# A change to a kernel

A Trainium2 kernel in raw Bass. Each change is traced through the code before it is run; then its result is given, and at the end why.

## The inputs

From the reference program:

~~~python
kernel_name = 'mk_cond_resid_d1_seqx_r2_b7dd5e'
_drawn_inputs = setup_inputs
def setup_inputs(seed: int=0):
    np.random.seed(seed)
    _w = jnp.asarray
    def _rec_inputs():
        import jax
        import jax.numpy as jnp
        _rk = jax.random.key(seed)
        x = -0.000125 + 0.9999 * jax.random.normal(jax.random.fold_in(_rk, 1), (32, 128, 2048), jnp.float32)
        _lenS = 128 - jax.random.randint(jax.random.fold_in(_rk, 7), (32,), 0, max(1, 128 // 4) + 1, jnp.int32)
        _lenS2 = 128 - jax.random.randint(jax.random.fold_in(_rk, 8), (32,), 0, max(1, 128 // 4) + 1, jnp.int32)
        itok_B_6_15 = jax.random.randint(jax.random.fold_in(_rk, 11), (32,), 6, 16, jnp.int32)
        return (x, itok_B_6_15)
    x, itok_B_6_15 = _rec_inputs()
    def _L0_cond_setup():
        import jax, jax.numpy as jnp
        import numpy as np
        B, S, D_IN, D_OUT = (4, 1024, 2048, 2048)
        RANK, MAX_LORAS = (16, 32)
        key = jax.random.key(seed)
        ks = jax.random.split(key, 6)
        x = jax.random.normal(ks[0], (B, S, D_IN), dtype=jnp.float32)
        adapter_ids = jax.random.randint(ks[1], (B,), 0, MAX_LORAS)
        base_weight = jax.random.normal(ks[2], (D_OUT, D_IN), dtype=jnp.float32) * D_IN ** (-0.5)
        base_bias = jax.random.normal(ks[3], (D_OUT,), dtype=jnp.float32) * 0.01
        lora_A_w = jax.random.normal(ks[4], (MAX_LORAS, RANK, D_IN), dtype=jnp.float32) * D_IN ** (-0.5)
        lora_B_w = jax.random.normal(ks[5], (MAX_LORAS, D_OUT, RANK), dtype=jnp.float32) * RANK ** (-0.5)
        return {'x': x, 'adapter_ids': adapter_ids, 'base_weight': base_weight, 'base_bias': base_bias, 'lora_A_w': lora_A_w, 'lora_B_w': lora_B_w}
    _L0_cond_all = _L0_cond_setup()
    _L0_cond_in = {k: v for k, v in _L0_cond_all.items() if k in ('base_weight', 'base_bias', 'lora_A_w', 'lora_B_w')}
    del _L0_cond_all
    return {'x': x, 'itok_B_6_15': itok_B_6_15, 'L0_cond_base_weight': _L0_cond_in['base_weight'], 'L0_cond_base_bias': _L0_cond_in['base_bias'], 'L0_cond_lora_A_w': _L0_cond_in['lora_A_w'], 'L0_cond_lora_B_w': _L0_cond_in['lora_B_w']}
def setup_inputs(seed=0):
    import zlib
    import numpy as np
    out = dict(_drawn_inputs(seed))
    spreads = {}
    factors = {'L0_cond_base_bias': 8.0}
    for name, (base, spread) in spreads.items():
        noise = np.random.default_rng([zlib.crc32(name.encode()), seed]).standard_normal(out[name].shape)
        drawn = base * np.exp(spread * noise) if base else spread * noise
        out[name] = jnp.asarray(drawn.astype(out[name].dtype))
    for name, factor in factors.items():
        out[name] = (out[name] * factor).astype(out[name].dtype)
    return out
~~~

## The kernel

This version passes the check below. Parts that the changes do not touch are left out, as marked.

~~~python
from collections import namedtuple
from contextlib import ExitStack
import numpy as np
import concourse.bass as bass
from concourse import mybir
from concourse.alu_op_type import AluOpType as ALU
P = 128
SEQS = 32
ROWS = 128
D_IN = 2048
D_OUT = 2048
RANK = 16
ADAPTERS = 32
CHUNKS = D_IN // P
KC = CHUNKS // 2
HALF = D_OUT // 2
BANK = 512
TILES = SEQS // 2
PAIRS = TILES // 2
PEELED = PAIRS - 2
SLOTS = 12
AHEAD = SLOTS - KC
AC = 2 * RANK
A_AT = (0, AC + HALF)
WIDE = AC + HALF + AC
BANKS_A = 3
COLS_A = (HALF + AC) // BANKS_A
H_BANK = (0, BANKS_A - 1)
H_AT = (0, COLS_A - AC)
DMA = 16
P1, P2, P6, P5, P4, P7, P3 = PHASES = range(7)
# ... lines 32 to 51 stand in the diff
    at = tile.j + d
    i, j = tile.i + at // 2, at % 2
    if isinstance(i, int) and not 0 <= i < PAIRS:
        return Tile(tile.ph + i // PAIRS, i % PAIRS, j)
    return Tile(tile.ph, i, j)
def row(tile):
    return 2 * tile.i + tile.j
def place(tile):
    return TILES * tile.ph + row(tile)
def nth(tile, phases):
    return TILES * phases.index(tile.ph) + row(tile)
def is_first(tile):
# ... lines 64 to 71 stand in the diff
def loads_before(ph):
    n = [0] * BUFFERS
    for q in range(ph):
        n[0] += PAIRS
        n[1] += PAIRS
# ... lines 77 to 84 stand in the diff
                    for b in at[j]:
                        n[b] += PAIRS
    return n
def stores_before(ph):
    n = [0] * BUFFERS
# ... lines 90 to 95 stand in the diff
                for b in OUT_AT[q][j]:
                    n[b] += PAIRS
    return n
LOADS = [loads_before(ph) for ph in range(len(PHASES) + 1)]
STORES = [stores_before(ph) for ph in range(len(PHASES) + 1)]
def pieces(ph, j):
    if ph not in H_PHASES:
        return [(o, 0, BANK, o * BANK) for o in range(2)]
    found, out = [], 0
    for o in range(BANKS_A):
        low = AC if (j == 0 and o == 0) else 0
# ... lines 107 to 110 left out
def slot(ph, k):
    return (KC * ph + k) % SLOTS
def slot_runs(ph):
# ... lines 114 to 120 stand in the diff
    with ctx:
        slab_at = (nc.sbuf_base + 31) // 32 * 32
# ... lines 123 to 125 left out
        def at(name, shape, dt, offset=None):
            o = spot[0] if offset is None else offset
            if offset is None:
                spot[0] += 4 * int(np.prod(shape[1:]))
                assert spot[0] <= slab_at + SLAB, spot[0] - slab_at - SLAB
            return nc.alloc_sbuf_tensor_at(name, shape, dt, offset=o)
        w_hi = at("w_hi", [P, SLOTS, WIDE], f32r)
        w_raw_at = spot[0]
        w_lo = at("w_lo", [P, SLOTS, HALF], f32r)
        w_raw = at("w_raw", [P, SLOTS, HALF], f32, offset=w_raw_at)
        x_hi = at("x_hi", [P, 2, KC, ROWS], f32r)
# ... lines 137 to 153 stand in the diff
            return ctx.enter_context(nc.semaphore(name))
        ids_in = sem("ids_in")
        first_in = [[sem(f"first_in{j}_{g}") for g in range(4)] for j in range(2)]
        pool_in = [sem(f"pool_in{b}") for b in range(BUFFERS)]
        pool_out = [sem(f"pool_out{b}") for b in range(BUFFERS)]
# ... lines 159 to 167 stand in the diff
        first_lo = sem("first_lo")
        x_summed = sem("x_summed")
# ... lines 170 to 172 left out
        w_lo_done = sem("w_lo_done")
        w_summed = sem("w_summed")
# ... lines 175 to 186 stand in the diff
        h_hi_done = sem("h_hi_done")
        h_cols_ready = sem("h_cols_ready")
        h_turned = sem("h_turned")
        h_ready = sem("h_ready")
        chunk_used = sem("chunk_used")
# ... lines 192 to 197 stand in the diff
        def x_count(tile):
            return place(tile) - 1
        def used_up(ph, k):
            return (TILES * ph + TILES - 1) * (KC - AHEAD) + k + 1
        def seq_of(tile, rows):
            return rows * TILES + row(tile)
        def h_at(tile):
            return (seq_of(tile, 1 if tile.ph in (P4, P7) else 0)) * RANK
        def whole_of(tile):
# ... lines 207 to 241 stand in the diff
                if not (isinstance(n, int) and n < 2):
                    sp.wait_ge(a_ready, n - 1)
                if tile.ph == P4:
                    sp.dma_start(a_raw[:, tile.j], aT[bass.ds(adapter, 1)]).then_inc(a_in[tile.j], DMA)
                else:
                    half = 1 if tile.ph == P2 else 0
# ... lines 248 to 272 stand in the diff
                    return
# ... lines 274 to 282 stand in the diff
                         P5: [x[bass.ds(TILES + t, 1), :, HALF:], x[bass.ds(t, 1), :, HALF:]],
                         P4: [x[bass.ds(TILES + t, 1), :, 0:HALF]],
                         P7: [u4[0, bass.ds(t, 1)]],
# ... lines 286 to 291 left out
            def store(tile):
                ph, i, j = tile
                if ph not in (P2, P5, P7, P3):
                    return
                t = row(tile)
                sp.wait_ge(acc_read, place(tile) + 1)
                wheres = {P2: [out[bass.ds(t, 1), :, 0:HALF]],
                          P5: [u4[0, bass.ds(t, 1)], u4[1, bass.ds(t, 1)]],
                          P7: [out[bass.ds(TILES + t, 1), :, HALF:]],
                          P3: [out[bass.ds(t, 1), :, HALF:]]}[ph]
                for b, where in zip(OUT_AT[ph][j], wheres):
                    sp.dma_start(where, pool[:, b]).then_inc(pool_out[b], DMA)
                if ph == P7:
                    sp.dma_start(out[bass.ds(TILES + t, 1), :, 0:HALF],
                                 keep[:, bass.ds(t * HALF, HALF)]).then_inc(keep_out, DMA)
# ... lines 307 to 328 left out
            def prep_load(i):
                for b, (half, k) in zip(PREP_AT, ((0, 0), (1, 0), (1, KC), (0, KC))):
                    if not (isinstance(i, int) and i == 0):
                        sp.wait_ge(pool_out[b], DMA * i)
                    sp.dma_start(pool[:, b], wT[half, bass.ds(k + i, 1)]).then_inc(pool_in[b], DMA)
            def prep_store(i):
                sp.wait_ge(w_summed, 4 * i + 4)
                for b, which in zip(PREP_AT, (1, 3, 0, 2)):
                    sp.dma_start(w_sums[which, bass.ds(i, 1)], pool[:, b]).then_inc(pool_out[b], DMA)
            def step(tile):
                ph, i, j = tile
                one, two = after(tile, 1), after(tile, 2)
                if two.ph < len(PHASES):
# ... lines 342 to 361 stand in the diff
            sp.dma_start(ids_sb[:], ids).then_inc(ids_in, DMA)
            first_group(0, 0)
            load_w(P1, 0)
            sp.wait_ge(ids_in, DMA)
# ... lines 366 to 394 left out
        def _(act):
# ... lines 396 to 403 left out
            def w_high(ph, k):
                s = slot(ph, k)
                act.wait_ge(w_in[s], DMA * ((KC * ph + k) // SLOTS + 1))
                nc.scalar.activation(w_hi[:, s, AC:AC + HALF], w_raw[:, s], COPY).then_inc(w_hi_done, 1)
            def a_high(tile):
# ... lines 409 to 412 left out
                else:
                    act.wait_ge(a_in[j], DMA * (PAIRS * H_PHASES.index(ph) + i + 1))
                if not (isinstance(n, int) and n < 2):
                    act.wait_ge(summed, place(tile) - 1)
                runs = slot_runs(ph)
# ... lines 418 to 461 stand in the diff
                    if one.ph in H_PHASES:
# ... lines 463 to 476 stand in the diff
                s = slice(2 * g, 2 * g + 2)
                nc.scalar.activation(x_hi[:, j, s], x_raw(j)[:, s], COPY).then_inc(first_hi, 1)
# ... lines 479 to 484 left out
            for g in range(1, 4):
# ... lines 486 to 488 left out
                w_high(P1, 2 * g + 1)
            for ph in PHASES:
                for i in range(PAIRS):
# ... lines 492 to 498 stand in the diff
            def x_low(tile):
                j = tile.j
                dve.wait_ge(x_hi_done, x_count(tile))
                nc.vector.tensor_tensor(x_lo[:, j], x_raw(j), x_hi[:, j], ALU.subtract).then_inc(x_lo_done, 1)
            def w_low(ph, k):
                s = slot(ph, k)
                dve.wait_ge(w_hi_done, KC * ph + k + 1)
                nc.vector.tensor_tensor(w_lo[:, s], w_raw[:, s], w_hi[:, s, AC:AC + HALF],
                                        ALU.subtract).then_inc(w_lo_done, 1)
            def a_low(tile):
                ph, i, j = tile
                dve.wait_ge(a_hi_done, nth(tile, H_PHASES) + 1)
                hi = A_AT[j]
                for s, k, m in slot_runs(ph):
# ... lines 513 to 540 stand in the diff
                n = TILES * H_ENDS.index(tile.ph) + row(tile)
                dve.wait_ge(summed, place(tile) + 1)
                dve.wait_ge(acc_read, TILES * (P1 if tile.ph == P2 else P5) + row(tile) + 1)
                nc.vector.tensor_tensor(h_sum[:], h_of(tile.j), h_part[:, bass.ds(row(tile) * AC, AC)],
                                        ALU.add).then_inc(h_paired, 1)
                dve.wait_ge(h_paired, n + 1)
                nc.vector.tensor_tensor(h_keep[:, bass.ds(h_at(tile), RANK)], h_sum[:, 0:RANK], h_sum[:, RANK:AC],
                                        ALU.add).then_inc(h_summed, 1)
# ... lines 549 to 563 stand in the diff
                dve.wait_ge(*whole_of(tile))
                if ph in ADD_PHASES:
                    dve.wait_ge(out_added, nth(tile, ADD_PHASES) + 1)
                if ph in (P7, P3):
                    b = OUT_AT[ph][j][0]
                    dve.wait_ge(pool_in[b], DMA * (LOADS[ph][b] + i + 1))
                if ph in (P1, P5):
                    nc.vector.tensor_copy(h_part[:, bass.ds(t * AC, AC)], h_of(j))
                if ph in H_PHASES:
                    parts = [(acc[j][:, o, low:low + n], first, n) for o, low, n, first in pieces(ph, j)]
# ... lines 574 to 584 stand in the diff
                            did = nc.vector.tensor_tensor(rows, sums, rows, ALU.add)
# ... lines 586 to 616 stand in the diff
                nc.vector.tensor_tensor(x_lo[:, j, s], x_raw(j)[:, s], x_hi[:, j, s],
                                        ALU.subtract).then_inc(first_lo, 1)
# ... lines 619 to 629 left out
            for ph in PHASES:
                for i in range(PAIRS):
# ... lines 632 to 638 stand in the diff
            def prep(i):
                b11, b12, b22, b21 = PREP_AT
                for b in PREP_AT:
                    gp.wait_ge(pool_in[b], DMA * (i + 1))
                for n, (to, one, two) in enumerate(((b11, b12, b11), (b12, b22, b12), (b22, b22, b11),
                                                    (b21, b21, b22))):
                    if n:
# ... lines 646 to 660 stand in the diff
                gp.wait_ge(acc_read, TILES * (P1 if ph == P2 else P6) + row(tile) + 1)
                for b in OUT_AT[ph][j]:
                    gp.wait_ge(pool_in[b], DMA * (LOADS[ph][b] + i + 1))
                    to = kept if ph == P4 else pool[:, b]
                    did = nc.gpsimd.tensor_tensor(to, pool[:, b], kept, ALU.add)
                did.then_inc(out_added, 1)
            def take_a(tile):
                j = tile.j
                gp.wait_ge(a_in[j], DMA * (PAIRS * H_PHASES.index(P4) + tile.i + 1))
                nc.gpsimd.tensor_tensor(a_raw[:, j, 0:KC], a_raw[:, j, KC:], a_raw[:, j, 0:KC],
# ... lines 671 to 697 stand in the diff
                    for j in range(2):
                        step(Tile(ph, i, j))
        @block.tensor
        def _(pe):
            def with_hi(ph, j, k, part):
                xs = (x_hi, x_lo)[part][:, j, k]
                s = slot(ph, k)
                if ph in H_PHASES:
                    base = (0, AC)[j]
                    for o in range(BANKS_A):
                        mm = nc.tensor.matmul(acc[j][:, o, 0:COLS_A], xs,
# ... lines 709 to 711 left out
                else:
                    for o in range(2):
                        mm = nc.tensor.matmul(acc[j][:, o], xs, w_hi[:, s, AC + o * BANK:AC + (o + 1) * BANK],
                                              start=(k == 0 and part == 0), stop=False)
                return mm
            def with_lo(ph, j, k):
                end = k == KC - 1
                for o, low, n, first in pieces(ph, j):
                    mm = nc.tensor.matmul(acc[j][:, o, low:low + n], x_hi[:, j, k],
                                          w_lo[:, slot(ph, k), first:first + n], start=False,
                                          stop=end and ph not in LORA_PHASES,
                                          skip_group_check=end and ph in H_PHASES and o == H_BANK[j])
                return mm
            def chunk(tile, k):
                ph, _, j = tile
                pe.wait_ge(w_hi_done, KC * ph + k + 1)
                with_hi(ph, j, k, 0)
                with_hi(ph, j, k, 1)
                pe.wait_ge(w_lo_done, KC * ph + k + 1)
                mm = with_lo(ph, j, k)
                if k < KC - AHEAD:
                    mm.then_inc(chunk_used, 1)
                if k == KC - 1:
                    mm.then_inc(summed, 1)
            def turn(tile):
                n = nth(tile, LORA_PHASES)
# ... lines 738 to 753 stand in the diff
            def begin(tile):
                ph, i, j = tile
                pe.wait_ge(x_lo_done, x_count(tile))
                pe.wait_ge(acc_read, place(tile) - 1)
                if ph in H_PHASES:
                    pe.wait_ge(a_ready, nth(tile, H_PHASES) + 1)
            def whole(tile):
                back = after(tile, -1)
# ... lines 762 to 786 left out
def kernel(x, itok_B_6_15, L0_cond_base_weight, L0_cond_base_bias, L0_cond_lora_A_w, L0_cond_lora_B_w):
    import concourse.bacc as bacc
    from concourse.bass_utils import run_bass_kernel_spmd
    def laid(a):
        return np.ascontiguousarray(a)
# ... lines 792 to 794 left out
    b = np.asarray(L0_cond_lora_B_w)
    arrays = {
# ... lines 797 to 803 stand in the diff
    }
    nc = bacc.Bacc("TRN2", target_bir_lowering=False, num_devices=1, dynamic_dma_scratch_size=1024)
# ... lines 806 to 813 stand in the diff
~~~

## The check

Each version is built for the chip and then run in the instruction-level simulator with its race detector on. The run must end, and the outputs must be finite and agree with the reference within bounds. A version can fail by a data race, a semaphore race, a deadlock, NaN or inf, wrong values, a read of memory that it has not written, or a refusal by the build. The simulator fills memory that was never written with NaN and refuses most reads of bytes that still belong to an earlier tile.

## Change 1, to the kernel above

~~~diff
--- before.py
+++ after.py
@@ -32,20 +32,19 @@
 H_PHASES = (P1, P2, P5, P4)
 LORA_PHASES = (P2, P4, P7, P3)
 H_ENDS = (P2, P4)
-SUM_PHASES = (P6, P5, P7, P3)
+SUM_PHASES = (P6, P7, P3)
 ADD_PHASES = (P2, P5, P4)
-MAIN = {P1: (0, 0), P2: (0, 1), P6: (1, 0), P5: (1, 0), P4: (1, 1), P7: (0, 0), P3: (0, 1)}
-MORE = {P6: ((ALU.add, (1, 1)), (ALU.subtract, (0, 0))),
-        P5: ((ALU.add, (1, 1)),),
-        P7: ((ALU.subtract, (1, 0)),),
-        P3: ((ALU.subtract, (1, 0)), (ALU.subtract, (1, 1)), (ALU.add, (0, 0)))}
-MORE_AT = {P6: ((4, 5), (4, 5)), P5: ((6,), (6,)), P7: ((3,), (5,)), P3: ((3, 5, 6), (3, 5, 6))}
+S1, S2 = 0, 1
+MAIN = {P1: (0, 0), P2: (0, 1), P6: (1, 0), P5: S1, P4: (1, 1), P7: (0, 0), P3: (0, 1)}
+MORE = {P6: ((1, 1), (0, 0)), P7: ((1, 0),), P3: (S2,)}
+MORE_AT = {P6: ((2, 4), (3, 5)), P7: ((3,), (5,)), P3: ((3,), (5,))}
 OUT_AT = {P2: ((6,), (2,)), P5: ((2, 3), (4, 5)), P4: ((2,), (4,)), P7: ((2,), (4,)), P3: ((2,), (4,))}
-B2_AT = 6
-BIAS2_AT = 2
+B_AT = 6
 PREP_AT = (2, 3, 4, 5)
 BUFFERS = 7
-SUMS_ON_VECTOR = False
+PIECES = (None,) + tuple((half, q) for half in range(2) for q in range(4))
+PIECE_IN = {P1: range(5), P6: range(5, 9)}
+COLS_B = 3 * RANK + 2
 TURN_AFTER, LORA_AFTER = 1, 2
 Tile = namedtuple("Tile", "ph i j")
 def after(tile, d):
@@ -64,8 +63,6 @@
     return isinstance(tile.i, int) and tile.i == 0 and tile.j == 0
 def is_last(tile):
     return isinstance(tile.i, int) and tile.i == PAIRS - 1 and tile.j == 1
-BIAS_LOAD = {Tile(P1, 1, 0): P2, Tile(P6, 1, 0): P4, Tile(P5, 1, 0): P7}
-BIAS_MAKE = {Tile(P1, 2, 0): P2, Tile(P6, 2, 0): P4, Tile(P7, 0, 0): P7}
 def sums_by(tile):
     before = TILES * sum(len(MORE[ph]) for ph in SUM_PHASES if ph < tile.ph)
     return before + len(MORE.get(tile.ph, ())) * (row(tile) if tile.ph in SUM_PHASES else 0)
@@ -77,8 +74,7 @@
         if q == P1:
             for b in PREP_AT:
                 n[b] += PAIRS
-        if q == P4:
-            n[B2_AT] += TILES
+        n[B_AT] += len(PIECE_IN.get(q, ()))
         for at in (MORE_AT.get(q), OUT_AT.get(q)):
             if at:
                 for j in range(2):
@@ -90,6 +86,9 @@
     for q in range(ph):
         if q == P1:
             for b in PREP_AT:
+                n[b] += PAIRS
+        if q == P6:
+            for b in (0, 1, 2, 3):
                 n[b] += PAIRS
         if q in (P2, P5, P7, P3):
             for j in range(2):
@@ -114,7 +113,10 @@
     first = slot(ph, 0)
     n = min(KC, SLOTS - first)
     return [(first, 0, n)] + ([(0, n, KC - n)] if n < KC else [])
-def lora_kernel(nc, xT, x, wT, bias, aT, bT, ids, w_sums, u4, out):
+def piece_at(tile):
+    n = tile.i - 1
+    return PIECE_IN[tile.ph][n] if tile.ph in PIECE_IN and 0 <= n < len(PIECE_IN[tile.ph]) else None
+def lora_kernel(nc, xT, x, wT, bias, aT, bT, ids, w_sums, s_sums, u4, bias_rows, b_stacks, out):
     f32, f32r = mybir.dt.float32, mybir.dt.float32r
     COPY = mybir.ActivationFunctionType.Copy
     ctx = ExitStack()
@@ -137,17 +139,16 @@
         x_lo = at("x_lo", [P, 2, KC, ROWS], f32r)
         pool = at("pool", [P, BUFFERS, HALF], f32)
         keep = at("keep", [P, TILES * HALF], f32)
-        b_raw = at("b_raw", [P, HALF], f32)
-        b_stack = at("b_stack", [P, HALF], f32r)
+        b_stack = at("b_stack", [P, 2, HALF], f32r)
         a_raw = at("a_raw", [P, 2, CHUNKS, RANK], f32)
         h_part = at("h_part", [P, TILES * AC], f32)
         h_keep = at("h_keep", [P, SEQS * RANK], f32)
         h_sum = at("h_sum", [P, AC], f32)
-        h_cols = at("h_cols", [P, 2, AC + AC], f32r)
+        h_cols = at("h_cols", [P, AC + AC], f32r)
         h_stack = at("h_stack", [P, ROWS], f32r)
         eye = at("eye", [P, P], f32r)
         ids_sb = at("ids_sb", [1, SEQS], mybir.dt.int32)
-        eye_raw = b_raw[:, 0:P]
+        eye_raw = pool[:, B_AT, 0:P]
         acc = [ctx.enter_context(nc.psum_tensor(f"acc{j}", [P, BANKS_A, BANK], f32)) for j in range(2)]
         turned = ctx.enter_context(nc.psum_tensor("turned", [P, BANK], f32))
         def sem(name):
@@ -159,9 +160,7 @@
         keep_out = sem("keep_out")
         w_in = [sem(f"w_in{s}") for s in range(SLOTS)]
         a_in = [sem(f"a_in{j}") for j in range(2)]
-        b_in = sem("b_in")
-        bias_in = sem("bias_in")
-        bias2_in = sem("bias2_in")
+        b_in = [sem(f"b_in{j}") for j in range(2)]
         eye_filled = sem("eye_filled")
         ready = sem("ready")
         first_hi = sem("first_hi")
@@ -175,12 +174,10 @@
         a_taken = sem("a_taken")
         a_hi_done = sem("a_hi_done")
         a_ready = sem("a_ready")
-        b_taken = sem("b_taken")
-        b_hi_done = sem("b_hi_done")
-        b_ready = sem("b_ready")
-        bias_taken = sem("bias_taken")
-        bias_hi_done = sem("bias_hi_done")
-        bias_ready = sem("bias_ready")
+        piece_hi_done = sem("piece_hi_done")
+        piece_split = sem("piece_split")
+        piece_out = sem("piece_out")
+        bias_spread = sem("bias_spread")
         out_added = sem("out_added")
         h_paired = sem("h_paired")
         h_summed = sem("h_summed")
@@ -192,6 +189,7 @@
         summed = sem("summed")
         lora_done = sem("lora_done")
         acc_read = sem("acc_read")
+        p7_kept = sem("p7_kept")
         block = ctx.enter_context(nc.Block())
         def x_raw(j):
             return pool[:, j].rearrange("p (k r) -> p k r", k=KC)
@@ -207,35 +205,44 @@
             if tile.ph in LORA_PHASES:
                 return lora_done, nth(tile, LORA_PHASES) + 1
             return summed, place(tile) + 1
-        def bias_count(ph):
-            return {P2: 1, P4: 2, P7: 3, P3: 3}[ph]
+        def piece_of(n, what):
+            return what[0:2 * KC, 0:P] if n == 0 else what
         @block.sync
         def _(sp):
             def adapter_of(seq):
                 return sp.value_load(ids_sb[0:1, bass.ds(seq, 1)], min_val=0, max_val=ADAPTERS - 1)
             def block_of(tile, which):
+                if which in (S1, S2):
+                    return s_sums[which, bass.ds(row(tile), 1)].rearrange("o p (k r) -> o p k r", k=KC)
                 rows, half = which
                 return xT[bass.ds(seq_of(tile, rows), 1), :, half * KC:(half + 1) * KC]
             def load_x(tile):
                 ph, i, j = tile
-                if place_known(tile) and place(tile) < 4:
+                if place(tile) < 4:
                     sp.wait_ge(first_lo, 7 + j)
                 else:
                     sp.wait_ge(x_lo_done, x_count(tile) - 2)
+                if ph in (P6, P5) and STORES[ph][j] + (i if ph == P6 else 0):
+                    sp.wait_ge(pool_out[j], DMA * (STORES[ph][j] + (i if ph == P6 else 0)))
+                if ph == P5:
+                    b = MORE_AT[P6][j][0]
+                    sp.wait_ge(pool_out[b], DMA * (STORES[P6][b] + i + 1))
                 sp.dma_start(x_raw(j), block_of(tile, MAIN[ph])).then_inc(pool_in[j], DMA)
                 if ph not in SUM_PHASES:
                     return
-                if isinstance(i, int) and i == 0:
-                    for b in MORE_AT[ph][j]:
-                        if STORES[ph][b]:
-                            sp.wait_ge(pool_out[b], DMA * STORES[ph][b])
-                back = len(MORE[ph]) if ph == P7 else 0
-                if not (isinstance(i, int) and sums_by(tile) - back <= 0):
-                    sp.wait_ge(x_summed, sums_by(tile) - back)
-                for (_, which), b in zip(MORE[ph], MORE_AT[ph][j]):
-                    sp.dma_start(pool[:, b], block_of(tile, which)).then_inc(pool_in[b], DMA)
-            def place_known(tile):
-                return isinstance(tile.i, int)
+                for n, (which, b) in enumerate(zip(MORE[ph], MORE_AT[ph][j])):
+                    stored = STORES[ph][b] + (i if ph == P6 and n == 0 else 0)
+                    if stored:
+                        sp.wait_ge(pool_out[b], DMA * stored)
+                    if sums_by(tile) - len(MORE[ph]) > 0:
+                        sp.wait_ge(x_summed, sums_by(tile) - len(MORE[ph]))
+                    sp.dma_start(pool[:, b].rearrange("p (k r) -> p k r", k=KC),
+                                 block_of(tile, which)).then_inc(pool_in[b], DMA)
+            def store_sums(tile):
+                _, i, j = tile
+                for n, b in enumerate((MORE_AT[P6][j][0], j)):
+                    sp.wait_ge(x_summed, sums_by(tile) + n + 1)
+                    sp.dma_start(s_sums[n, bass.ds(row(tile), 1)], pool[:, b]).then_inc(pool_out[b], DMA)
             def load_a(tile):
                 n = nth(tile, H_PHASES)
                 adapter = adapter_of(seq_of(tile, 0 if tile.ph in (P1, P2) else 1))
@@ -248,25 +255,47 @@
                     sp.dma_start(a_raw[:, tile.j, 0:KC],
                                  aT[bass.ds(adapter, 1), :, half * KC:(half + 1) * KC]).then_inc(a_in[tile.j], DMA)
             def load_b(tile):
+                ph, i, j = tile
                 n = nth(tile, LORA_PHASES)
-                adapter = adapter_of(seq_of(tile, 0 if tile.ph in (P2, P3) else 1))
-                if not (isinstance(n, int) and n == 0):
-                    sp.wait_ge(b_ready, n)
-                def rows(half):
-                    return bT[bass.ds(adapter, 1), :, half * HALF:(half + 1) * HALF].to_broadcast([2, RANK, HALF])
-                sp.dma_start(b_raw[0:AC], rows(0 if tile.ph in (P2, P4) else 1)).then_inc(b_in, DMA)
-                if tile.ph == P4:
-                    sp.dma_start(pool[0:AC, B2_AT], rows(1)).then_inc(pool_in[B2_AT], DMA)
-            def load_bias(ph):
-                if ph == P2:
-                    sp.wait_ge(ready, 1)
+                adapter = adapter_of(seq_of(tile, 0 if ph in (P2, P3) else 1))
+                if n == 0:
+                    sp.wait_ge(bias_spread, 2 * DMA)
+                if n < 2:
+                    sp.wait_ge(piece_out, DMA * (2 + 3 * 4))
+                elif ph == P4 and i == 0:
+                    sp.wait_ge(piece_out, DMA * (2 + 3 * 8))
+                if n >= 2:
+                    sp.wait_ge(lora_done, n - 1)
+                half = 0 if ph in (P2, P4) else 1
+                sp.dma_start(b_stack[0:COLS_B, j], b_stacks[bass.ds(adapter, 1), half]).then_inc(b_in[j], DMA)
+            def load_piece(n):
+                if n:
+                    sp.wait_ge(piece_split, n)
+                if n == 0:
+                    what = bias
                 else:
-                    sp.wait_ge(bias_ready, bias_count(ph) - 1)
-                half = 1 if ph == P7 else 0
-                sp.dma_start(b_raw[64:65], bias[:, half * HALF:(half + 1) * HALF]).then_inc(bias_in, DMA)
-                if ph == P4:
-                    sp.wait_ge(pool_out[BIAS2_AT], DMA * STORES[P6][BIAS2_AT])
-                    sp.dma_start(pool[64:65, BIAS2_AT], bias[:, HALF:]).then_inc(bias2_in, DMA)
+                    half, q = PIECES[n]
+                    what = bT[8 * q:8 * q + 8, :, half * HALF:(half + 1) * HALF].rearrange("a r n -> (a r) n")
+                if n == PIECE_IN[P6][0]:
+                    sp.wait_ge(pool_out[B_AT], DMA * STORES[P6][B_AT])
+                sp.dma_start(piece_of(n, pool[:, B_AT]), what).then_inc(pool_in[B_AT], DMA)
+            def store_piece(n):
+                sp.wait_ge(piece_split, n + 1)
+                if n == 0:
+                    for part in range(2):
+                        sp.dma_start(bias_rows[part], piece_of(n, b_stack[:, part])).then_inc(piece_out, DMA)
+                    return
+                half, q = PIECES[n]
+                for first, part in ((0, 0), (RANK, 0), (2 * RANK, 1)):
+                    sp.dma_start(b_stacks[8 * q:8 * q + 8, half, first:first + RANK],
+                                 b_stack[:, part]).then_inc(piece_out, DMA)
+            def spread_bias():
+                sp.wait_ge(piece_out, 2 * DMA)
+                for half in range(2):
+                    rows = bias_rows[:, half * KC:(half + 1) * KC].rearrange("q p n -> q (p n)")
+                    sp.dma_start(b_stacks[:, half, 3 * RANK:COLS_B],
+                                 rows.rearrange("(o q) n -> o q n", o=1).to_broadcast([ADAPTERS, 2, HALF])
+                                 ).then_inc(bias_spread, DMA)
             def load_out(tile):
                 ph, i, j = tile
                 if ph not in OUT_AT:
@@ -274,9 +303,11 @@
                 t = row(tile)
                 if is_first(tile):
                     if ph == P5:
-                        sp.wait_ge(x_summed, sums_by(Tile(P5, 0, 0)))
+                        sp.wait_ge(x_summed, sums_by(tile))
                     if ph == P7:
                         sp.wait_ge(out_added, nth(Tile(P4, 0, 0), ADD_PHASES) + TILES)
+                if ph == P2 and i == 0 and j == 0:
+                    sp.wait_ge(piece_split, len(PIECE_IN[P1]))
                 if ph == P4:
                     sp.wait_ge(out_added, nth(tile, ADD_PHASES) - 1)
                 whats = {P2: [x[bass.ds(t, 1), :, 0:HALF]],
@@ -342,20 +373,25 @@
                     load_x(two)
                     if two.ph in H_PHASES:
                         load_a(two)
+                load_out(tile)
+                if ph == P1 and j == 1:
+                    prep_load(i)
+                if j == 0 and piece_at(tile) is not None:
+                    load_piece(piece_at(tile))
                 if is_last(tile) and one.ph < len(PHASES):
                     load_w_rest(one.ph)
+                if one.ph == P6:
+                    store_sums(one)
+                if place(tile):
+                    store(after(tile, -1))
+                if one.ph in LORA_PHASES:
+                    load_b(one)
                 if j == 0 and (place(tile) - 2) // 2 in range(PAIRS):
                     prep_store((place(tile) - 2) // 2)
-                if place(tile):
-                    store(after(tile, -1))
-                if one.ph < len(PHASES):
-                    load_out(one)
-                    if one.ph in LORA_PHASES:
-                        load_b(one)
-                if tile in BIAS_LOAD:
-                    load_bias(BIAS_LOAD[tile])
-                if ph == P1 and j == 0:
-                    prep_load(i)
+                if j == 0 and i > 0 and piece_at(Tile(ph, i - 1, 0)) is not None:
+                    store_piece(piece_at(Tile(ph, i - 1, 0)))
+                if tile == Tile(P1, 3, 0):
+                    spread_bias()
             def first_group(j, g):
                 s = slice(2 * g, 2 * g + 2)
                 sp.dma_start(x_raw(j)[:, s], xT[j, :, s]).then_inc(first_in[j][g], DMA)
@@ -418,44 +454,35 @@
                 for s, k, m in runs:
                     did = nc.scalar.activation(w_hi[:, s:s + m, A_AT[j]:A_AT[j] + RANK], a_raw[:, j, k:k + m], COPY)
                 did.then_inc(a_hi_done, 1)
-            def b_high(tile):
-                n = nth(tile, LORA_PHASES)
-                if tile.ph == P4:
-                    act.wait_ge(b_taken, row(tile) + 1)
-                else:
-                    act.wait_ge(b_in, DMA * (n + 1))
+            def piece_high(n):
+                act.wait_ge(pool_in[B_AT], DMA * (LOADS[P1 if n < 5 else P6][B_AT] + (n if n < 5 else n - 5) + 1))
                 if n:
-                    act.wait_ge(lora_done, n)
-                nc.scalar.activation(b_stack[0:AC], b_raw[0:AC], COPY).then_inc(b_hi_done, 1)
-            def bias_high(ph):
-                if ph == P4:
-                    act.wait_ge(bias_taken, 1)
-                else:
-                    act.wait_ge(bias_in, DMA * bias_count(ph))
-                if ph == P2:
-                    act.wait_ge(ready, 1)
-                else:
-                    act.wait_ge(lora_done, TILES * LORA_PHASES.index(ph))
-                nc.scalar.activation(b_stack[64:65], b_raw[64:65], COPY).then_inc(bias_hi_done, 1)
+                    act.wait_ge(piece_out, DMA * (2 + 3 * (n - 1)))
+                if n == PIECE_IN[P6][0]:
+                    act.wait_ge(lora_done, TILES)
+                nc.scalar.activation(piece_of(n, b_stack[:, 0]), piece_of(n, pool[:, B_AT]),
+                                     COPY).then_inc(piece_hi_done, 1)
             def h_high(tile):
                 n = nth(tile, LORA_PHASES)
                 if tile.ph in H_ENDS:
                     act.wait_ge(h_summed, TILES * H_ENDS.index(tile.ph) + row(tile) + 1)
                 if n:
                     act.wait_ge(h_turned, n)
+                elif n == 0:
+                    act.wait_ge(ready, 1)
                 h = h_keep[:, bass.ds(h_at(tile), RANK)].rearrange("p (c r) -> p c r", c=1)
-                nc.scalar.activation(h_cols[:, 0, 0:AC + AC].rearrange("p (c r) -> p c r", c=2)[:, :, 0:RANK],
+                nc.scalar.activation(h_cols[:].rearrange("p (c r) -> p c r", c=2)[:, :, 0:RANK],
                                      h.to_broadcast([P, 2, RANK]), COPY).then_inc(h_hi_done, 1)
             def h_out(tile):
                 n = nth(tile, LORA_PHASES)
                 act.wait_ge(h_turned, n + 1)
                 if n:
                     act.wait_ge(lora_done, n)
-                nc.scalar.activation(h_stack[:], turned[:, 0:ROWS], COPY).then_inc(h_ready, 1)
+                nc.scalar.activation(h_stack[0:COLS_B], turned[0:COLS_B, 0:ROWS], COPY).then_inc(h_ready, 1)
             def step(tile):
                 ph, i, j = tile
                 back, one = after(tile, -1), after(tile, 1)
-                if place(tile) and back.ph in LORA_PHASES:
+                if place(tile) and back.ph in H_ENDS:
                     h_high(back)
                 if one.ph < len(PHASES):
                     x_high(one)
@@ -463,14 +490,17 @@
                         a_high(one)
                 if place(tile) and back.ph in LORA_PHASES:
                     h_out(back)
-                if tile in BIAS_MAKE:
-                    bias_high(BIAS_MAKE[tile])
-                if ph in LORA_PHASES:
-                    b_high(tile)
+                if is_first(tile) and place(tile):
+                    for k in range(KC - 2, KC):
+                        w_high(ph, k)
+                if ph in (P7, P3):
+                    h_high(tile)
+                if j == 1 and piece_at(tile) is not None:
+                    piece_high(piece_at(tile))
                 if i >= PEELED and ph + 1 < len(PHASES):
                     w_high(ph + 1, row(tile) - 2 * PEELED)
                 if is_last(tile) and ph + 1 < len(PHASES):
-                    for k in range(AHEAD, KC):
+                    for k in range(AHEAD, KC - 2):
                         w_high(ph + 1, k)
             def first_high(j, g):
                 act.wait_ge(first_in[j][g], DMA)
@@ -492,7 +522,6 @@
                     for j in range(2):
                         if place(Tile(ph, i, j)):
                             step(Tile(ph, i, j))
-            h_high(Tile(P3, PAIRS - 1, 1))
             h_out(Tile(P3, PAIRS - 1, 1))
         @block.vector
         def _(dve):
@@ -513,28 +542,24 @@
                     did = nc.vector.tensor_tensor(w_hi[:, s:s + m, hi + RANK:hi + AC], a_raw[:, j, k:k + m],
                                                   w_hi[:, s:s + m, hi:hi + RANK], ALU.subtract)
                 did.then_inc(a_ready, 1)
-            def b_low(tile):
-                dve.wait_ge(b_hi_done, nth(tile, LORA_PHASES) + 1)
-                nc.vector.tensor_tensor(b_stack[AC:2 * AC], b_raw[0:AC], b_stack[0:AC],
-                                        ALU.subtract).then_inc(b_ready, 1)
-            def bias_low(ph):
-                if ph == P4:
-                    dve.wait_ge(bias_in, DMA * bias_count(P4))
-                    dve.wait_ge(bias2_in, DMA)
-                    nc.vector.tensor_tensor(b_raw[64:65], b_raw[64:65], pool[64:65, BIAS2_AT],
-                                            ALU.subtract).then_inc(bias_taken, 1)
-                dve.wait_ge(bias_hi_done, bias_count(ph))
-                nc.vector.tensor_tensor(b_stack[96:97], b_raw[64:65], b_stack[64:65],
-                                        ALU.subtract).then_inc(bias_ready, 1)
+            def piece_low(n):
+                dve.wait_ge(piece_hi_done, n + 1)
+                nc.vector.tensor_tensor(piece_of(n, b_stack[:, 1]), piece_of(n, pool[:, B_AT]),
+                                        piece_of(n, b_stack[:, 0]), ALU.subtract).then_inc(piece_split, 1)
             def sum_x(tile):
                 ph, i, j = tile
                 dve.wait_ge(pool_in[j], DMA * (LOADS[ph][j] + i))
-                for n, ((op, _), b) in enumerate(zip(MORE[ph], MORE_AT[ph][j])):
-                    single = MORE_AT[ph][0] == MORE_AT[ph][1]
-                    dve.wait_ge(pool_in[b], DMA * (LOADS[ph][b] + (row(tile) if single else i) + 1))
-                    if n:
-                        dve.wait_ge(x_summed, sums_by(tile) + n)
-                    nc.vector.tensor_tensor(pool[:, j], pool[:, j], pool[:, b], op).then_inc(x_summed, 1)
+                for b in MORE_AT[ph][j]:
+                    dve.wait_ge(pool_in[b], DMA * (LOADS[ph][b] + i + 1))
+                if ph == P6:
+                    s1, more = MORE_AT[P6][j]
+                    nc.vector.tensor_tensor(pool[:, s1], pool[:, j], pool[:, s1], ALU.add).then_inc(x_summed, 1)
+                    dve.wait_ge(x_summed, sums_by(tile) + 1)
+                    nc.vector.tensor_tensor(pool[:, j], pool[:, s1], pool[:, more],
+                                            ALU.subtract).then_inc(x_summed, 1)
+                else:
+                    b = MORE_AT[ph][j][0]
+                    nc.vector.tensor_tensor(pool[:, j], pool[:, j], pool[:, b], ALU.subtract).then_inc(x_summed, 1)
             def h_of(j):
                 return acc[j][:, H_BANK[j], H_AT[j]:H_AT[j] + AC]
             def h_total(tile):
@@ -549,15 +574,13 @@
             def h_low(tile):
                 n = nth(tile, LORA_PHASES)
                 dve.wait_ge(h_hi_done, n + 1)
-                h = h_keep[:, bass.ds(h_at(tile), RANK)].rearrange("p (c r) -> p c r", c=1)
-                both = h_cols[:, 0, 0:AC + AC].rearrange("p (c r) -> p c r", c=2)
-                nc.vector.tensor_tensor(both[:, :, RANK:AC], h.to_broadcast([P, 2, RANK]), both[:, :, 0:RANK],
+                nc.vector.tensor_tensor(h_cols[:, RANK:AC], h_keep[:, bass.ds(h_at(tile), RANK)], h_cols[:, 0:RANK],
                                         ALU.subtract).then_inc(h_cols_ready, 1)
-            def take_b(tile):
-                dve.wait_ge(b_in, DMA * (nth(tile, LORA_PHASES) + 1))
-                dve.wait_ge(pool_in[B2_AT], DMA * (LOADS[P4][B2_AT] + row(tile) + 1))
-                nc.vector.tensor_tensor(b_raw[0:AC], b_raw[0:AC], pool[0:AC, B2_AT],
-                                        ALU.subtract).then_inc(b_taken, 1)
+            def keep_sums(tile):
+                dve.wait_ge(summed, place(tile) + 1)
+                rows = keep[:, bass.ds(row(tile) * HALF, HALF)]
+                nc.vector.tensor_tensor(rows, acc[tile.j][:, 0:2].rearrange("p b n -> p (b n)"), rows,
+                                        ALU.add).then_inc(p7_kept, 1)
             def read_out(tile):
                 ph, i, j = tile
                 t = row(tile)
@@ -574,11 +597,11 @@
                 else:
                     parts = [(acc[j][:, 0:2].rearrange("p b n -> p (b n)"), 0, HALF)]
                 for sums, first, n in parts:
-                    kept = keep[:, bass.ds(t * HALF + first, n)]
+                    to = keep[:, bass.ds(t * HALF + first, n)]
                     if ph == P1:
-                        did = nc.vector.tensor_copy(kept, sums)
-                    if ph in (P6, P4, P7):
-                        did = nc.vector.tensor_tensor(kept, sums, kept, ALU.add)
+                        did = nc.vector.tensor_copy(to, sums)
+                    if ph in (P6, P4):
+                        did = nc.vector.tensor_tensor(to, sums, to, ALU.add)
                     if ph in (P2, P5, P7, P3):
                         for b in OUT_AT[ph][j]:
                             rows = pool[:, b, first:first + n]
@@ -586,31 +609,34 @@
                 did.then_inc(acc_read, 1)
             def step(tile):
                 ph, i, j = tile
-                back, one, two = after(tile, -1), after(tile, 1), after(tile, 2)
-                if place(tile):
-                    if back.ph in H_ENDS:
-                        h_total(back)
-                    if back.ph in LORA_PHASES:
-                        h_low(back)
-                if one.ph < len(PHASES):
+                back, one = after(tile, -1), after(tile, 1)
+                if place(tile) and back.ph in H_ENDS:
+                    h_total(back)
+                    h_low(back)
+                if place(tile) and back.ph == P7:
+                    keep_sums(back)
+                if one.ph in SUM_PHASES:
+                    sum_x(one)
+                elif one.ph < len(PHASES):
                     x_low(one)
-                    if one.ph in H_PHASES:
-                        a_low(one)
+                if one.ph in H_PHASES and one.ph < len(PHASES):
+                    a_low(one)
+                if is_first(tile) and place(tile):
+                    for k in range(KC - 2, KC):
+                        w_low(ph, k)
                 if place(tile):
                     read_out(back)
-                if tile in BIAS_MAKE:
-                    bias_low(BIAS_MAKE[tile])
-                if ph in LORA_PHASES:
-                    b_low(tile)
+                if one.ph in SUM_PHASES:
+                    x_low(one)
+                if ph in (P7, P3):
+                    h_low(tile)
+                if j == 1 and piece_at(tile) is not None:
+                    piece_low(piece_at(tile))
                 if i >= PEELED and ph + 1 < len(PHASES):
                     w_low(ph + 1, row(tile) - 2 * PEELED)
-                if SUMS_ON_VECTOR and two.ph in SUM_PHASES:
-                    sum_x(two)
                 if is_last(tile) and ph + 1 < len(PHASES):
-                    for k in range(AHEAD, KC):
+                    for k in range(AHEAD, KC - 2):
                         w_low(ph + 1, k)
-                if one.ph == P4:
-                    take_b(one)
             def first_low_part(j, g):
                 dve.wait_ge(first_hi, 2 * g + j + 1)
                 s = slice(2 * g, 2 * g + 2)
@@ -632,7 +658,6 @@
                     for j in range(2):
                         if place(Tile(ph, i, j)):
                             step(Tile(ph, i, j))
-            h_low(Tile(P3, PAIRS - 1, 1))
             read_out(Tile(P3, PAIRS - 1, 1))
         @block.gpsimd
         def _(gp):
@@ -646,15 +671,6 @@
                         gp.wait_ge(w_summed, 4 * i + n)
                     nc.gpsimd.tensor_tensor(pool[:, to], pool[:, one], pool[:, two],
                                             ALU.subtract).then_inc(w_summed, 1)
-            def sum_x(tile):
-                ph, i, j = tile
-                gp.wait_ge(pool_in[j], DMA * (LOADS[ph][j] + i))
-                for n, ((op, _), b) in enumerate(zip(MORE[ph], MORE_AT[ph][j])):
-                    single = MORE_AT[ph][0] == MORE_AT[ph][1]
-                    gp.wait_ge(pool_in[b], DMA * (LOADS[ph][b] + (row(tile) if single else i) + 1))
-                    if n:
-                        gp.wait_ge(x_summed, sums_by(tile) + n)
-                    nc.gpsimd.tensor_tensor(pool[:, j], pool[:, j], pool[:, b], op).then_inc(x_summed, 1)
             def add_out(tile):
                 ph, i, j = tile
                 kept = keep[:, bass.ds(row(tile) * HALF, HALF)]
@@ -671,27 +687,23 @@
                                         ALU.subtract).then_inc(a_taken, 1)
             def step(tile):
                 ph, i, j = tile
-                one, two = after(tile, 1), after(tile, 2)
-                if not SUMS_ON_VECTOR and two.ph in SUM_PHASES:
-                    sum_x(two)
+                two = after(tile, 2)
                 if two.ph == P4:
                     take_a(two)
+                if ph in ADD_PHASES:
+                    add_out(tile)
                 if ph == P1 and j == 1:
                     prep(i)
-                if one.ph in ADD_PHASES:
-                    add_out(one)
             nc.gpsimd.memset(eye_raw, 0.0).then_inc(eye_filled, 1)
             gp.wait_ge(eye_filled, 1)
             nc.gpsimd.affine_select(out=eye_raw, in_=eye_raw, compare_op=ALU.not_equal, fill=1.0, base=0,
                                     pattern=[[-1, P]], channel_multiplier=1).then_inc(eye_filled, 1)
             gp.wait_ge(eye_filled, 2)
             nc.gpsimd.tensor_copy(eye[:], eye_raw).then_inc(eye_filled, 1)
-            nc.gpsimd.memset(b_stack[:].bitcast(f32), 0.0).then_inc(eye_filled, 1)
             nc.gpsimd.memset(h_cols[:].bitcast(f32), 0.0).then_inc(eye_filled, 1)
+            gp.wait_ge(eye_filled, 4)
+            nc.gpsimd.memset(h_cols[:, 3 * RANK:COLS_B].bitcast(f32), 1.0).then_inc(eye_filled, 1)
             gp.wait_ge(eye_filled, 5)
-            nc.gpsimd.memset(h_cols[:, 1, 0:1].bitcast(f32), 1.0).then_inc(eye_filled, 1)
-            nc.gpsimd.memset(h_cols[:, 1, AC:AC + 1].bitcast(f32), 1.0).then_inc(eye_filled, 1)
-            gp.wait_ge(eye_filled, 7)
             gp.nop().then_inc(ready, 1)
             for ph in PHASES:
                 for i in range(PAIRS):
@@ -738,16 +750,17 @@
                 pe.wait_ge(h_cols_ready, n + 1)
                 if not (isinstance(n, int) and n == 0):
                     pe.wait_ge(h_ready, n)
-                nc.tensor.matmul(turned[:, 0:ROWS], h_cols[:].rearrange("p a b -> p (a b)"), eye[:],
+                nc.tensor.matmul(turned[0:COLS_B, 0:ROWS], h_cols[:, 0:COLS_B], eye[:],
                                  start=True, stop=True).then_inc(h_turned, 1)
             def low_rank(tile):
                 ph, _, j = tile
                 n = nth(tile, LORA_PHASES)
-                pe.wait_ge(bias_ready, bias_count(ph))
-                pe.wait_ge(b_ready, n + 1)
+                pe.wait_ge(b_in[j], DMA * (PAIRS * LORA_PHASES.index(ph) + tile.i + 1))
+                if ph == P7:
+                    pe.wait_ge(p7_kept, row(tile) + 1)
                 pe.wait_ge(h_ready, n + 1)
                 for o, low, m, first in pieces(ph, j):
-                    mm = nc.tensor.matmul(acc[j][:, o, low:low + m], h_stack[:], b_stack[:, first:first + m],
+                    mm = nc.tensor.matmul(acc[j][:, o, low:low + m], h_stack[0:COLS_B], b_stack[0:COLS_B, j, first:first + m],
                                           start=False, stop=True,
                                           skip_group_check=(ph in H_PHASES and o == H_BANK[j]))
                 mm.then_inc(lora_done, 1)
@@ -797,7 +810,7 @@
         "xT": laid(x.reshape(SEQS, ROWS, CHUNKS, P).transpose(0, 3, 2, 1)),
         "x": laid(x),
         "wT": laid(w.reshape(2, HALF, CHUNKS, P).transpose(0, 2, 3, 1)),
-        "bias": laid(np.asarray(L0_cond_base_bias).reshape(1, D_OUT)),
+        "bias": laid(np.asarray(L0_cond_base_bias).reshape(2 * KC, P)),
         "aT": laid(a.reshape(ADAPTERS, RANK, CHUNKS, P).transpose(0, 3, 2, 1)),
         "bT": laid(b.transpose(0, 2, 1)),
         "ids": laid(np.asarray(itok_B_6_15).reshape(1, SEQS)),
@@ -806,8 +819,11 @@
     aps = [nc.dram_tensor(name, v.shape, mybir.dt.from_np(v.dtype), kind="ExternalInput").ap()
            for name, v in arrays.items()]
     w_sums = nc.dram_tensor("w_sums", (4, KC, P, HALF), mybir.dt.float32, kind="Internal").ap()
+    s_sums = nc.dram_tensor("s_sums", (2, TILES, P, HALF), mybir.dt.float32, kind="Internal").ap()
+    bias_rows = nc.dram_tensor("bias_rows", (2, 2 * KC, P), mybir.dt.float32r, kind="Internal").ap()
+    b_stacks = nc.dram_tensor("b_stacks", (ADAPTERS, 2, COLS_B, HALF), mybir.dt.float32r, kind="Internal").ap()
     u4 = nc.dram_tensor("u4", (2, TILES, P, HALF), mybir.dt.float32, kind="Internal").ap()
     out = nc.dram_tensor("out", (SEQS, ROWS, D_OUT), mybir.dt.float32, kind="ExternalOutput").ap()
-    lora_kernel(nc, *aps, w_sums, u4, out)
+    lora_kernel(nc, *aps, w_sums, s_sums, u4, bias_rows, b_stacks, out)
     r = run_bass_kernel_spmd(nc, [arrays], core_ids=[0])
     return r.results[0]["out"]
~~~

### Trace

1. Hunks in order.
- Tables: P5 leaves `SUM_PHASES`. `MORE_AT[P6]` becomes `((2, 4), (3, 5))`. B_AT is 6. Pieces 0..4 run in P1 and 5..8 in P6.
- BIAS tables are removed. LOADS[6] gains the pieces. STORES gains buffers 0..3 for P6.
- Allocation: b_raw is gone, b_stack is [P, 2, HALF], h_cols is [P, 64], and eye_raw now lies in pool[:, 6, 0:128].
- Semaphores: b_in per j, piece_hi_done, piece_split, piece_out, bias_spread and p7_kept.
- SP: load_x has new pool_out waits. store_sums, load_piece, store_piece and spread_bias are new, and the step is reordered.
- ACT: piece_high is new, h_high moves, and the last two weight chunks are shifted.
- DVE: sum_x arrives from GpSimd. piece_low and keep_sums are new.
- GpSimd: sum_x and the b_stack memset are gone, and add_out is later.
- PE: operands narrow to COLS_B = 50, and it waits on b_in[j] and p7_kept.
- Host: DRAM tensors s_sums, bias_rows and b_stacks.

2. Arithmetic of the new low-rank stack. h_cols holds hi 0:16, lo 16:32, hi 32:48 and ones 48:50. b_stacks rows are B hi, B hi, B lo, bias hi, bias lo. That gives hi·hi + lo·hi + hi·lo + bias. Eight adapters of 16 rows make 128 partitions per piece, and pieces 1..4 cover half 0 while 5..8 cover half 1. The spread reads bias_rows[:, 8*half:8*half+8] as 1024 columns per part. The values agree.

3. Does P4 lose a needed subtraction? Formerly P4 used half 0 minus half 1, and P7 then added its whole result to keep. Now P4 takes half 0 only, and `keep_sums` adds P7's main sum before low_rank. PE waits `p7_kept, row(tile) + 1` before adding half 1. `dve.wait_ge(summed, place(tile) + 1)` precedes the read, so the result is the same and the PSUM read is ordered against the low-rank write.

4. Does b_stack get overwritten too early? Piece 4 loads at P1 i=5 and is stored at i=6. The first P2 load waits `piece_out, DMA * (2 + 3 * 4)`, which is all 14 stores. Piece 5 waits `lora_done, TILES`. P4's first pair waits 26 stores. These reuses are closed.

5. eye_raw and piece 0. GpSimd writes pool[:, 6, 0:128] by memset and affine_select and reads it by tensor_copy, then increments ready. SP calls load_piece(0) at P1(1,0), writing pool[0:16, 6, 0:128]. With n = 0 there is no piece_split wait, and the removed load_bias carried `sp.wait_ge(ready, 1)`. Is SP ordered otherwise? load_x(P1,2,0) waits x_lo_done >= 1, a DVE count. prep_store(0), which waits on w_summed, comes later in the same step. No printed line orders this DMA after GpSimd. The startup lines of SP and PE are left out, so an unseen wait could supply the edge. This stays a possible race.

6. SP's P6 loads and the order of its stores. At step tile = P2(7,0), after(tile, 2) gives at = 2, i = 8, j = 0, so two = P6(0,0). `load_x(two)` is called near the top of the step.
- P6(0,0) has place 32, so x_lo_done >= 32 - 1 - 2 = 29 is the first wait, reachable from tiles already loaded.
- `if ph in (P6, P5) and STORES[ph][j] + ...`: STORES[P6][0] = 0 and i = 0, so no wait.
- The loop over MORE takes n = 0, b = 2, with `stored = STORES[ph][b] + (i if ph == P6 and n == 0 else 0)`.

7. STORES[P6][2] by hand. stores_before(2) walks q = P1 and q = P2. P1 adds PAIRS = 8 through PREP_AT. P2 has OUT_AT ((6,), (2,)), so j = 1 adds 8 to buffer 2. The total is 16, and SP waits pool_out[2] >= 256.

8. Which stores has SP issued by then? prep_store(0..7) gives 8 to buffer 2. The call `store(after(tile, -1))` stores the previous tile: P2(0,1) at step P2(1,0), and so on. P2(6,1) is stored at step P2(7,0) itself, but below load_x. P2(7,1) is stored only at step P6(0,0). So at the wait 8 + 6 = 14 stores have been issued, for i = 0..5, giving at most 224.

9. Could another producer fill pool_out[2]? Piece stores count on piece_out, keep stores on keep_out, and store_sums reaches buffer 2 first when one = P6(0,0), at step P2(7,1), which is later. No other printed `pool_out` increment comes from another queue. The two missing stores stand after the wait in SP's own stream, so 256 never arrives. The old P6 table used buffers 4 and 5, whose 8 prep stores were already issued, so the old wait could be met.

10. Does anything rescue or precede this inside P1 and P2?
- load_out(P2,0,0) waits piece_split >= 5, and piece 4 is split at P1(5,1).
- prep_load(i) waits for i earlier stores. At P1(1,1), prep_store(0) was issued at P1(1,0), so it is met.
- Moving load_out to its own tile still puts the load before the store in the following step. GpSimd's add_out follows at the same tile.
- The w_high shift puts chunks 6 and 7 at the first tile of the next phase, still before PE needs them there.
Execution therefore reaches P2(7,0).

11. Remaining places. P5(0,0) needs pool_out[0] = 8. store_sums(P6,7,0) is issued at step P6(6,1), before load_x at P6(7,0), so that wait can be met. In sum_x the second instruction waits x_summed for the first. P7 and P3 read buffers 3 and 5, whose stores are all issued before P4. b_in counts 8 per phase per j, matching the PE wait.

12. Weighing. The hang at SP's wait for pool_out[2] >= 256 holds on every schedule, because SP waits for DMAs it would issue later. The missing ready edge on pool buffer 6 would come earlier in time, but it depends on unseen startup lines and on how the detector judges accesses far apart in time. The forecast is a deadlock at the end of P2, with a data race as the second candidate.

Verdict before the run: it deadlocks (chance of passing: 3 in 100).

### Result

The version was refused by the build.

~~~text
ValueError: only gpsimd can initiate dmas that cast (dtypes that differ, or float32r to float32r), but attempted to cast in_=AP(tensor=SBTensorHandle(name='b_stack_56', shape=VecI64([128, 2, 1024]), dtype=dt.float32r, base_partition=0, manual_sbuf_range=(213120, 221312), manual_base_name='b_stack', donated_from=None), offset=0, ap=[[2048, 16], [1, 128]], const_val=None, runtime_checks=(), dep_tracking_offset=None) to out=AP(tensor=DRamTensorHandle(name='bias_rows', shape=VecI64([2, 16, 128]), dtype=dt.float32r, base_partition=0, manual_sbuf_range=None, manual_base_name=None, donated_from=None), offset=0, ap=[[128, 16], [1, 128]], const_val=None, runtime_checks=(), dep_tracking_offset=None)
  line 210, in lora_kernel: @block.sync
  line 419, in _: step(Tile(ph, i, j))
  line 392, in step: store_piece(piece_at(Tile(ph, i - 1, 0)))
  line 286, in store_piece: sp.dma_start(bias_rows[part], piece_of(n, b_stack[:, part])).then_inc(piece_out, DMA)
~~~

## Trying a fix

The message names `store_piece`: SP copies `b_stack`, a float32r tensor, to float32r `bias_rows`. The Trainium skill's page "DMA: Bandwidth & Descriptors" says a float32r source is read as float32, so a float32r destination always casts, which only GpSimd may do. `b_stacks` repeats the slip in three more DMAs. The values are already rounded, so float32 DRAM tensors and float32 views of `b_stack` suffice, on the same queue. Steps 6 to 8 then hold: SP waits for `pool_out[2]` at 256 before issuing the last stores. P2 occupies buffers 2 and 6, so P6 must use 3, 4 and 5: 3 and 5 for sums, 4 shared, reloaded after the preceding tile's sums. Step 5's buffer 6 also needs a wait on `ready`.

~~~diff
--- before.py
+++ after.py
@@ -38,5 +38,5 @@
 MAIN = {P1: (0, 0), P2: (0, 1), P6: (1, 0), P5: S1, P4: (1, 1), P7: (0, 0), P3: (0, 1)}
 MORE = {P6: ((1, 1), (0, 0)), P7: ((1, 0),), P3: (S2,)}
-MORE_AT = {P6: ((2, 4), (3, 5)), P7: ((3,), (5,)), P3: ((3,), (5,))}
+MORE_AT = {P6: ((3, 4), (5, 4)), P7: ((3,), (5,)), P3: ((3,), (5,))}
 OUT_AT = {P2: ((6,), (2,)), P5: ((2, 3), (4, 5)), P4: ((2,), (4,)), P7: ((2,), (4,)), P3: ((2,), (4,))}
 B_AT = 6
@@ -89,5 +89,5 @@
                 n[b] += PAIRS
         if q == P6:
-            for b in (0, 1, 2, 3):
+            for b in (0, 1, 3, 5):
                 n[b] += PAIRS
         if q in (P2, P5, P7, P3):
@@ -235,6 +235,7 @@
                     if stored:
                         sp.wait_ge(pool_out[b], DMA * stored)
-                    if sums_by(tile) - len(MORE[ph]) > 0:
-                        sp.wait_ge(x_summed, sums_by(tile) - len(MORE[ph]))
+                    back = 0 if b in MORE_AT[ph][1 - j] else len(MORE[ph])
+                    if sums_by(tile) - back > 0:
+                        sp.wait_ge(x_summed, sums_by(tile) - back)
                     sp.dma_start(pool[:, b].rearrange("p (k r) -> p k r", k=KC),
                                  block_of(tile, which)).then_inc(pool_in[b], DMA)
@@ -268,9 +269,11 @@
                     sp.wait_ge(lora_done, n - 1)
                 half = 0 if ph in (P2, P4) else 1
-                sp.dma_start(b_stack[0:COLS_B, j], b_stacks[bass.ds(adapter, 1), half]).then_inc(b_in[j], DMA)
+                sp.dma_start(b_stack[0:COLS_B, j].bitcast(f32),
+                             b_stacks[bass.ds(adapter, 1), half]).then_inc(b_in[j], DMA)
             def load_piece(n):
                 if n:
                     sp.wait_ge(piece_split, n)
                 if n == 0:
+                    sp.wait_ge(ready, 1)
                     what = bias
                 else:
@@ -284,10 +287,11 @@
                 if n == 0:
                     for part in range(2):
-                        sp.dma_start(bias_rows[part], piece_of(n, b_stack[:, part])).then_inc(piece_out, DMA)
+                        sp.dma_start(bias_rows[part],
+                                     piece_of(n, b_stack[:, part]).bitcast(f32)).then_inc(piece_out, DMA)
                     return
                 half, q = PIECES[n]
                 for first, part in ((0, 0), (RANK, 0), (2 * RANK, 1)):
                     sp.dma_start(b_stacks[8 * q:8 * q + 8, half, first:first + RANK],
-                                 b_stack[:, part]).then_inc(piece_out, DMA)
+                                 b_stack[:, part].bitcast(f32)).then_inc(piece_out, DMA)
             def spread_bias():
                 sp.wait_ge(piece_out, 2 * DMA)
@@ -551,5 +555,6 @@
                 dve.wait_ge(pool_in[j], DMA * (LOADS[ph][j] + i))
                 for b in MORE_AT[ph][j]:
-                    dve.wait_ge(pool_in[b], DMA * (LOADS[ph][b] + i + 1))
+                    loaded = row(tile) if b in MORE_AT[ph][1 - j] else i
+                    dve.wait_ge(pool_in[b], DMA * (LOADS[ph][b] + loaded + 1))
                 if ph == P6:
                     s1, more = MORE_AT[P6][j]
@@ -821,6 +826,6 @@
     w_sums = nc.dram_tensor("w_sums", (4, KC, P, HALF), mybir.dt.float32, kind="Internal").ap()
     s_sums = nc.dram_tensor("s_sums", (2, TILES, P, HALF), mybir.dt.float32, kind="Internal").ap()
-    bias_rows = nc.dram_tensor("bias_rows", (2, 2 * KC, P), mybir.dt.float32r, kind="Internal").ap()
-    b_stacks = nc.dram_tensor("b_stacks", (ADAPTERS, 2, COLS_B, HALF), mybir.dt.float32r, kind="Internal").ap()
+    bias_rows = nc.dram_tensor("bias_rows", (2, 2 * KC, P), mybir.dt.float32, kind="Internal").ap()
+    b_stacks = nc.dram_tensor("b_stacks", (ADAPTERS, 2, COLS_B, HALF), mybir.dt.float32, kind="Internal").ap()
     u4 = nc.dram_tensor("u4", (2, TILES, P, HALF), mybir.dt.float32, kind="Internal").ap()
     out = nc.dram_tensor("out", (SEQS, ROWS, D_OUT), mybir.dt.float32, kind="ExternalOutput").ap()
~~~

Equal float32 types remove the cast from every new DMA, and the bytes stay the rounded ones. P6 no longer waits for stores of P2 that SP has yet to issue, because buffers 3, 4 and 5 need only the eight preparation stores. The shared buffer 4 makes SP wait for the vector sums of the same step, which need nothing that SP issues later. Left-out waits in `load_out`, and a possible rule on float32r matmul operands written through float32 views, remain the risks. Chance of passing: 64 in 100.

The patched version stopped with an error in the simulator.

~~~text
RuntimeError: Attempt to read from psum tensor acc0 but that data is in the middle of an accumulation group. 
~~~

### A second try, on top of the first

The first fault is gone: the build now accepts the DMAs, and another fault that the refusal hid shows. The message says that `acc0` is read inside an open accumulation group. `keep_sums`, added by change 1, reads `acc[tile.j][:, 0:2]` after `summed`. That count comes with chunk `KC - 1`, where `stop=end and ph not in LORA_PHASES` leaves P7's group open until `low_rank`. The semaphores order this read but do not close the group. This repair is to end P7's main group before the read, and the low-rank product must not continue a closed group. Starting a second group overwrites the main sums, so `keep_sums` must first add them to the output rows too. That way no `skip_group_check` is widened, as a mere `stop` would require.

~~~diff
--- before.py
+++ after.py
@@ -584,7 +584,10 @@
             def keep_sums(tile):
                 dve.wait_ge(summed, place(tile) + 1)
+                b = OUT_AT[P7][tile.j][0]
+                dve.wait_ge(pool_in[b], DMA * (LOADS[P7][b] + tile.i + 1))
+                sums = acc[tile.j][:, 0:2].rearrange("p b n -> p (b n)")
                 rows = keep[:, bass.ds(row(tile) * HALF, HALF)]
-                nc.vector.tensor_tensor(rows, acc[tile.j][:, 0:2].rearrange("p b n -> p (b n)"), rows,
-                                        ALU.add).then_inc(p7_kept, 1)
+                nc.vector.tensor_tensor(rows, sums, rows, ALU.add)
+                nc.vector.tensor_tensor(pool[:, b], sums, pool[:, b], ALU.add).then_inc(p7_kept, 1)
             def read_out(tile):
                 ph, i, j = tile
@@ -593,4 +596,6 @@
                 if ph in ADD_PHASES:
                     dve.wait_ge(out_added, nth(tile, ADD_PHASES) + 1)
+                if ph == P7:
+                    dve.wait_ge(p7_kept, t + 1)
                 if ph in (P7, P3):
                     b = OUT_AT[ph][j][0]
@@ -737,5 +742,5 @@
                     mm = nc.tensor.matmul(acc[j][:, o, low:low + n], x_hi[:, j, k],
                                           w_lo[:, slot(ph, k), first:first + n], start=False,
-                                          stop=end and ph not in LORA_PHASES,
+                                          stop=end and (ph not in LORA_PHASES or ph == P7),
                                           skip_group_check=end and ph in H_PHASES and o == H_BANK[j])
                 return mm
@@ -767,5 +772,5 @@
                 for o, low, m, first in pieces(ph, j):
                     mm = nc.tensor.matmul(acc[j][:, o, low:low + m], h_stack[0:COLS_B], b_stack[0:COLS_B, j, first:first + m],
-                                          start=False, stop=True,
+                                          start=(ph == P7), stop=True,
                                           skip_group_check=(ph in H_PHASES and o == H_BANK[j]))
                 mm.then_inc(lora_done, 1)
~~~

Both PSUM banks of a P7 tile are now closed before `keep_sums` reads them. `low_rank` waits for `p7_kept`, opens and closes its own group, and `read_out` adds only that product to rows that already hold the main sums. The extra `pool_in` wait is met by a load that SP issues one step earlier. The new risks are that wait's place before `sum_x`, and left-out lines of `load_out`, which may lack an edge for the stored sums. Chance of passing: 72 in 100.

The patched version passed the check.

The run confirms that the check now passes; it was not run on a chip. The patch cures the fault for the check: P7's low-rank product has a group of its own, at the price of accumulation in PSUM, one more vector addition and a `p7_kept` wait. A `stop` on P7's last chunk, with a wider `skip_group_check` on the low-rank product, was another possible repair. "Must not continue a closed group" is a choice of this patch and not a shown rule. Neither the wait on `ready`, which rests on left-out startup lines, nor the buffer change was tested alone. "need only the eight preparation stores" is true of P6's first tiles: buffers 3 and 5 add `i`.

## Why change 1 failed

Outside GpSimd a DMA may not cast, and float32r to float32r counts as a cast; the message gives the rule. Before the change no printed DMA touched a float32r tile: B and the bias arrived in float32 `b_raw` and, for P4, in float32 `pool` too, and ACT and DVE wrote the split values on chip.

The second rule is that the simulator refuses a read of PSUM whose accumulation group, here one of matmuls without `skip_group_check`, has not been stopped. Before the change P7's sums were read after `low_rank`, whose `stop=True` closes the group. The PSUM page of the Trainium skill says that hardware allows a synchronised read of a partial sum in the middle of a group, and that `last_mm` has no observable effect. On this second point, then, only the check objects.

On a chip. The build refuses this version, so no program exists and nothing reaches a chip.

The trace in hindsight. Step 1 listed "DRAM tensors s_sums, bias_rows and b_stacks" without their dtypes, and step 4 followed the `b_stack` DMAs only for reuse. The allocation of `b_stack`, the two `mybir.dt.float32r` declarations and the SP queue were all printed, so the refusal could be read beforehand.

Step 3 ordered the read in `keep_sums` but did not ask whether P7's group was closed there. The printed `stop=end and ph not in LORA_PHASES` answers that.

The deadlock of steps 6 to 9 recounts correctly: 16 stores are required and 14 issued. The failing version never ran it, since the build stops first. The patched version lacks it: P6 no longer uses buffer 2. The possible race of step 5 was not run either; the patched version adds `sp.wait_ge(ready, 1)`, and no run shows whether it was needed.

Step 11 errs slightly: the P5(7,1) store to buffer 5 is issued in the step P4(0,0), not before P4. It still precedes the P7 loads.

To carry over. When a change adds DMAs on SP or ACT that touch float32r tiles or tensors, write down the dtype of both sides of each one: float32r to float32r is refused as a cast outside GpSimd, although the two names match. When it adds a read of PSUM, find the matmul whose `stop` closes the group before that read.
